# A change to a kernel

A Trainium2 kernel in Tile. Each change is traced through the code before it is run; then its result is given, and at the end why.

## The inputs

From the reference program:

~~~python
kernel_name = 'mk_seq_postln_d4_jaxref_r8_66d21c'
~~~

The reference program's inputs, by name, type and shape:

~~~text
L0_attn_tokens: float32 [8, 256, 128]
L0_attn_norm_w: float32 [128]
L0_attn_a: float32 [16, 64, 64]
L0_attn_b: float32 [16, 8, 64]
L0_attn_c: float32 [16, 64, 8]
L0_attn_skip: float32 [16, 8]
L0_attn_w_out: float32 [128, 128]
L0_attn_b_out: float32 [128]
L0_ffn_router_w: float32 [8, 128]
L0_ffn_w1: float32 [8, 128, 256]
L0_ffn_w2: float32 [8, 256, 128]
L1_attn_latent_queries: float32 [1, 64, 16, 8]
L1_attn_W_k: float32 [128, 128]
L1_attn_W_v: float32 [128, 128]
L1_attn_W_g: float32 [1024, 128]
L1_attn_W_p: float32 [128, 128]
L1_ffn_gate_w: float32 [64, 128]
L1_ffn_gate_bias: float32 [64]
L1_ffn_eg_w: float32 [64, 64, 128]
L1_ffn_eu_w: float32 [64, 64, 128]
L1_ffn_ed_w: float32 [64, 128, 64]
L1_ffn_sg_w: float32 [128, 128]
L1_ffn_su_w: float32 [128, 128]
L1_ffn_sd_w: float32 [128, 128]
L2_attn_Wq: float32 [128, 128]
L2_attn_Wk: float32 [128, 128]
L2_attn_Wv: float32 [128, 256]
L2_attn_Wg: float32 [128, 256]
L2_attn_Wgk: float32 [128, 4]
L2_attn_bgk: float32 [4]
L2_attn_Wo: float32 [256, 128]
L2_attn_gnorm_w: float32 [64]
L2_ffn_router_w: float32 [160, 128]
L2_ffn_expert_bias: float32 [160]
L2_ffn_w_gate: float32 [160, 64, 128]
L2_ffn_w_down: float32 [160, 128, 64]
L2_ffn_w_gate_shared: float32 [64, 128]
L2_ffn_w_down_shared: float32 [128, 64]
L3_attn_ln1_w: float32 [6, 128]
L3_attn_ln1_b: float32 [6, 128]
L3_attn_wq: float32 [6, 128, 128]
L3_attn_wk: float32 [6, 128, 128]
L3_attn_wv: float32 [6, 128, 128]
L3_attn_wo: float32 [6, 128, 128]
L3_attn_bo: float32 [6, 128]
L3_attn_ln2_w: float32 [6, 128]
L3_attn_ln2_b: float32 [6, 128]
L3_attn_w1: float32 [6, 128, 512]
L3_attn_w2: float32 [6, 512, 128]
L3_ffn_router_prob: float32 [4, 256, 4]
L3_ffn_norm_w: float32 [128]
L3_ffn_norm_b: float32 [128]
L3_ffn_q_w: float32 [128, 128]
L3_ffn_q_b: float32 [128]
L3_ffn_k_w: float32 [128, 128]
L3_ffn_k_b: float32 [128]
L3_ffn_v_w: float32 [128, 128]
L3_ffn_v_b: float32 [128]
L3_ffn_o_w: float32 [128, 128]
L3_ffn_o_b: float32 [128]
~~~

## The kernel

This version passes the check below. Parts that the changes do not touch are left out, as marked.

~~~python
from contextlib import ExitStack
import numpy as np
import concourse.bass as bass
import concourse.tile as tile
from concourse import mybir
from concourse.masks import make_identity
from concourse._compat import with_exitstack
F32 = mybir.dt.float32
I32 = mybir.dt.int32
U32 = mybir.dt.uint32
AF = mybir.ActivationFunctionType
ALU = mybir.AluOpType
AX = mybir.AxisListType
P = 128
B, T, D = 8, 256, 128
NT = B * T
NG = 4
GT = NT // NG
HT = NT // 2
TILE, BLOCK = 64, 8
EXPERTS, TOP = 160, 8
NEG = -1.0e30
class Lane:
    def __init__(self, tc, ctx, i):
        self.i = i
        self.small = ctx.enter_context(tc.tile_pool(name=f"small{i}", bufs=3))
        self.ps = ctx.enter_context(tc.tile_pool(name=f"ps_{i}", bufs=2, space=bass.MemoryType.PSUM))
        self.work = None
@with_exitstack
def tile_post_ln_blocks(ctx: ExitStack, tc: tile.TileContext, I, out: bass.AP):
    nc = tc.nc
    V, S, G, PE = nc.vector, nc.scalar, nc.gpsimd, nc.tensor
    const = ctx.enter_context(tc.tile_pool(name="const", bufs=1))
    lanes = [Lane(tc, ctx, i) for i in range(2)]
    norms = [ctx.enter_context(tc.tile_pool(name=f"norm{g}", bufs=2)) for g in range(NG)]
    xs = [ctx.enter_context(tc.tile_pool(name=f"xs{g}", bufs=2)) for g in range(NG)]
    dram = ctx.enter_context(tc.tile_pool(name="dram", bufs=1, space=bass.MemoryType.DRAM))
    def bank(pool):
        return pool.tile([P, 512], F32, tag=pool.name, name=pool.name)
    def quarters(t):
        return t.rearrange("p (a b) -> p a b", b=P)
    def load(pool, key, tag=None):
        ap = I[key]
        t = pool.tile(list(ap.shape), F32, tag=tag or key, name=tag or key)
        nc.sync.dma_start(out=t, in_=ap)
        return t
    def load_row(pool, key):
        n = I[key].shape[1]
        t = pool.tile([P, n], F32, tag=key, name=key)
        nc.sync.dma_start(out=t, in_=I[key].partition_broadcast(P))
        return t
    ident = const.tile([P, P], F32, tag="ident", name="ident")
    make_identity(nc, ident)
    magic = const.tile([P, 16], U32, tag="magic", name="magic")
    V.memset(magic, 0x5F3759E0)
    ones = const.tile([P, 160], F32, tag="ones", name="ones")
    V.memset(ones, 1.0)
    def bc_last(ap, n):
        return ap.unsqueeze(len(ap.shape)).to_broadcast(list(ap.shape) + [n])
    def inv_sqrt(pool, var, n, eps, scale=1.0):
        def t(tag, dt=F32):
            return pool.tile([P, n], dt, tag=f"{tag}{n}", name=tag)
# ... lines 63 to 76 left out
    def normalize(g, dst, src, eps=1e-5):
        st = norms[g].tile([P, 4, 6], F32, tag="bn_st", name="bn_st")
        mv = norms[g].tile([P, 4, 2], F32, tag="bn_mv", name="bn_mv")
# ... lines 80 to 83 left out
        off = norms[g].tile([P, 2], F32, tag="bn_off", name="bn_off")
# ... lines 85 to 93 left out
    def transpose4(src, pool):
        ps = quarters(bank(pool))
        for j in range(4):
            PE.transpose(ps[:, j, :], src[:, j, :], ident)
        return ps
    x, xT = [None] * NG, [None] * NG
    acc = [None] * NG
    def tokens(g, src):
        t = xs[g].tile([P, 4, D], F32, tag="x", name="x")
        normalize(g, t, src)
        return t
    def transposed(ln, g, src):
        t = xtp[g].tile([P, GT], F32, tag="xT", name="xT")
        S.copy(quarters(t), transpose4(src, ln.ps))
        return t
    def mixed(ln, g, src):
        x[g] = tokens(g, src)
        xT[g] = transposed(ln, g, x[g])
    def close(ln, g):
        y = xs[g].tile([P, GT], F32, tag="x", name="y")
        V.tensor_tensor(y, acc[g], xT[g], ALU.add)
        x[g] = tokens(g, transpose4(quarters(y), ln.ps))
        xT[g] = transposed(ln, g, x[g])
    def l0_attn(x):
        TB = 16
        cols = [slice(32 * c, 32 * c + 32) for c in range(4)]
        sides = [slice(0, 64), slice(64, 128)]
        with ExitStack() as es:
            wp = es.enter_context(tc.tile_pool(name="l0w", bufs=1))
            wk = es.enter_context(tc.tile_pool(name="l0k", bufs=2))
# ... lines 124 to 132 left out
            xnT = wp.tile([P, T // 2, 2, B], F32, tag="xnT", name="xnT")
            xd = wp.tile([P, T // 2, 2, 2, B], F32, tag="xd", name="xd")
            outsT = wp.tile([P, B, T], F32, tag="outsT", name="outsT")
            states = []
            for h in range(2):
                states.append([])
                for k in range(2):
                    t = wp.tile([P, TB * 4 * 32 + 8], F32, tag=f"st{h}{k}", name=f"st{h}{k}")
                    (V if h else G).memset(t, 0.0)
                    states[h].append(t)
            for g in range(NG):
                sq = wk.tile([P, 4, D], F32, tag="sq", name="sq")
                G.tensor_tensor(out=sq, in0=x[g], in1=x[g], op=ALU.mult)
                ms = lanes[g % 2].small.tile([P, 4], F32, tag="ms", name="ms")
                V.tensor_reduce(ms, sq, AX.X, ALU.add)
                r = inv_sqrt(norms[g], ms, 4, 1e-4, 1.0 / D)
                xs = wk.tile([P, 4, D], F32, tag="xs", name="xs")
# ... lines 150 to 162 left out
            ps_m = es.enter_context(tc.tile_pool(name="ps_s", bufs=4, space=bass.MemoryType.PSUM))
            HB = TB // 2
            def inputs(n):
# ... lines 166 to 169 left out
                def product(u, h, s, c):
                    return PE.matmul(
                        us[h][sides[c], :, u, s, :, c, :],
                        lhsT=b_sb[:, u, 4 * h + 2 * s + c, :],
                        rhs=xd[:, n // 2 : (n + HB) // 2, u, :, :],
                        start=(u == 0 and s == 0),
                        stop=False,
                        skip_group_check=True,
                    )
# ... lines 179 to 182 left out
                return us, todo
            def outputs(blk):
                st = [states[h][blk % 2][:, : TB * 4 * 32] for h in range(2)]
                st = [t.rearrange("p (t u k e z b) -> p t u k e z b", t=TB // 2, u=2, k=4, e=2, z=2) for t in st]
# ... lines 187 to 190 left out
                def product(u, k, q):
                    return PE.matmul(
                        pm[cols[q], u],
                        lhsT=c_sb[:, u, 2 * q + k, :],
                        rhs=st[q // 2][:, :, u, 2 * (q % 2) + k, :, 1, :],
                        start=(u == 0 and k == 0),
                        stop=(u == 1 and k == 1),
                        skip_group_check=True,
                    )
                def finish():
                    for u in range(2):
                        o = outsT[:, :, blk * TB : (blk + 1) * TB].rearrange("p b (t u) -> p t u b", u=2)[:, :, u]
                        V.scalar_tensor_tensor(o, xnT[:, ts, u], skip, pm[:, u, :, 0], ALU.mult, ALU.add)
                        V.tensor_tensor(o, pm[:, u, :, 1], o, ALU.add)
# ... lines 205 to 211 left out
            def in_turn(m):
                nonlocal last
                if last is not None:
                    behind(m.ins, last, "steps in turn")
                last = m.ins
            outs, finish, ended = [], None, [[], []]
            prev = [states[h][1][:, (TB - 1) * 128 :] for h in range(2)]
            for n in range(T):
# ... lines 220 to 226 left out
                for h in range(2):
# ... lines 228 to 244 left out
                    if t == 0 and blk > 1:
                        tc.add_manual_dep(
# ... lines 247 to 266 left out
            for g in range(NG):
                xb = wk.tile([P, 4, D], F32, tag="sq", name="xb")
# ... lines 269 to 283 left out
    def experts(half, name, units, func, comb_d, rows, gated=False, shared=None, also=None):
# ... lines 285 to 288 left out
        def down(w, h, g, begin, end):
            PE.matmul(acc[g], lhsT=w, rhs=h, start=begin, stop=end, skip_group_check=True)
        def run(u, wg, wu, wd, bc, begin, end):
            for i, g in enumerate(half):
                pg = bank(ps_m)
                PE.matmul(pg, lhsT=wg, rhs=xT[g], start=True, stop=True)
                h = mp.tile([P, GT], F32, tag="h", name="h", bufs=4)
# ... lines 296 to 308 left out
        for u in range(units):
            c = u % chunk
            if c == 0:
                w = []
                for part in ("g", "u", "d") if gated else ("g", "d"):
                    t = mp.tile([P, chunk, P], F32, tag="w" + part, name="w" + part)
                    nc.sync.dma_start(out=t, in_=I[f"{name}_w{part}"][:, u : u + chunk, :])
                    w.append(t)
            if rows(u) != have:
                have = rows(u)
                bc = mp.tile([P, HT], F32, tag="bc", name="bc")
                n = P // len(have)
                for i, e in enumerate(have):
                    nc.sync.dma_start(
                        out=bc[i * n : (i + 1) * n, :], in_=comb_d[e : e + 1, :].partition_broadcast(n)
                    )
            run(
                u, w[0][:, c, :], w[1][:, c, :] if gated else None, w[-1][:, c, :], bc,
                u == 0, u == units - 1 and shared is None,
            )
        if shared is not None:
            run(units, *shared, None, False, True)
        while todo:
            down(*todo.pop(0))
    def l0_experts(half):
        experts(half, "F0", 16, AF.Gelu, comb0[half[0] // 2], lambda u: [u // 2], also=clear)
    def l1_experts(half):
        experts(half, "F1", 32, AF.Silu, comb1[half[0] // 2], lambda u: [2 * u, 2 * u + 1], True, shared1)
    def clear(h, u, i, after):
        n = places // (4 * P)
        at = u * 2 + i
        for b in range(at * n // 32, (at + 1) * n // 32):
            ld = nc.sync.dma_start(
                out=placed[h][b * 4 * P : (b + 1) * 4 * P, :].rearrange("(p c) d -> p c d", c=4),
                in_=zero.unsqueeze(1).to_broadcast([P, 4, D]),
            ).ins
            tc.add_manual_dep(
                ld, after.name, mybir.DependencyInfo(mybir.DependencyClass.Sync, mybir.DependencyReason.DATA),
                reason="behind the scan",
            )
    def to_dram(ln, g, comb_d, cg, n):
        ps = bank(ln.ps)
        for j in range(4):
            PE.transpose(ps[:n, j * P : (j + 1) * P], cg[:, j, :], ident)
        ct = ln.route.tile([P, GT], F32, tag="ct", name="ct")[:n]
        S.copy(ct, ps[:n])
        nc.sync.dma_start(out=comb_d[g // 2][:, (g % 2) * GT : (g % 2 + 1) * GT], in_=ct)
    own_blocks = EXPERTS // BLOCK
    blocks = own_blocks + HT * TOP // TILE // BLOCK
    places = blocks * BLOCK * TILE
    chosen, upto, count, weight = [None] * NG, [None] * NG, [None] * NG, [None] * NG
    row, share, placed_at = [None] * NG, [None] * NG, [None] * NG
    sums = [None] * NG
    placing = [[], []]
    rest = [None]
    piece_of = [None, None]
    def behind(ins, other, why):
        tc.add_manual_dep(
            ins, other.name, mybir.DependencyInfo(mybir.DependencyClass.NoSync, mybir.DependencyReason.DATA), reason=why
        )
    def pause(after):
        m = G.memset(idle, 0.0).ins
        behind(m, after, "a rest between transfers")
        rest[0] = m
    def ranks(ln, g, sel, cg, rk, part):
        n = EXPERTS
        chosen[g], weight[g] = sel, cg
        V.tensor_tensor(part[:, 0, :], sel[:, 0, :], sel[:, 1, :], ALU.add)
        for j in range(2):
            V.tensor_tensor(part[:, j + 1, :], part[:, j, :], sel[:, j + 2, :], ALU.add)
        for h in range(2):
            ps = bank(ln.ps)[:, : 2 * n].rearrange("p (a b) -> p a b", b=n)
            PE.matmul(ps, lhsT=upper, rhs=sel[:, 2 * h : 2 * h + 2, :], start=True, stop=False, skip_group_check=True)
            if h == 0:
                PE.matmul(ps[:, 1, :], lhsT=ones[:, :P], rhs=sel[:, 0, :], start=False, stop=True, skip_group_check=True)
            else:
                PE.matmul(ps, lhsT=ones[:, :P], rhs=part[:, :2, :], start=False, stop=True, skip_group_check=True)
            S.copy(rk[:, 2 * h : 2 * h + 2, :], ps)
        pc = bank(ln.ps)[:, :n]
        PE.matmul(pc, lhsT=ones[:, :P], rhs=part[:, 2, :], start=True, stop=True)
        cnt = pp.tile([P, EXPERTS], F32, tag=f"cnt{g % 2}", name="cnt")
        V.tensor_copy(cnt, pc)
        upto[g], count[g] = rk, cnt
    def plan(half):
        n = EXPERTS
        def t(tag, dt=F32):
            return pp.tile([P, n], dt, tag=tag, name=tag)
        c0, c1 = (count[g] for g in half)
        whole, size, end, jump = t("whole", U32), t("size"), t("end"), t("jump")
        V.tensor_tensor(size, c0, c1, ALU.add)
        V.tensor_scalar(size, size, TILE - 1.0, TILE - 1.0, ALU.add, ALU.max)
        V.tensor_copy(whole, size)
        V.tensor_scalar(whole, whole, 0xFFFFFFFF - (TILE - 1), None, ALU.bitwise_and)
        V.tensor_scalar(size, whole, -float(TILE), 0.0, ALU.add, ALU.max)
        V.tensor_tensor_scan(end, ones, size, 0.0, ALU.mult, ALU.add)
        et = pp.tile([P, 1], F32, tag="et", name="et")
        own = t("own_c")
        V.scalar_tensor_tensor(own, end, tile_at, ones, ALU.is_le, ALU.mult, accum_out=et)
        ei = pp.tile([P, 16], I32, tag="ei", name="ei", bufs=2)
        V.tensor_scalar(et, et, n - 1.0, 16.0, ALU.min, ALU.mult)
        V.tensor_scalar(ei, pieces, et, None, ALU.add)
        V.tensor_tensor(end, end, size, ALU.subtract)
        V.scalar_tensor_tensor(jump, end, TILE * (n - 1.0), first_at, ALU.add, ALU.subtract)
        placing[half[0] // 2] = []
        for g, c in zip(half, (None, c0)):
            place(lanes[g % 2], g, c, jump)
        piece_of[half[0] // 2] = ei
    def lay_out(hf, k, after):
        n = I["F2_w"].shape[1]
        t = gp.tile([P, 8, D], F32, tag="got", name="got").rearrange("p a b -> p (a b)")
        G.indirect_dma_start(t, None, I["F2_w"], bass.IndirectOffsetOnAxis(piece_of[hf][:, k : k + 1], 0))
        behind(nc.sync.dma_start(out=further[hf][:, k * n : (k + 1) * n], in_=t).ins, after, "paced by blocks")
    def place(ln, g, before, jump):
        n, k, h = EXPERTS, TOP, g // 2
        at = upto[g]
        if before is not None:
            V.tensor_tensor(at, at, before.unsqueeze(1).to_broadcast([P, 4, n]), ALU.add)
        far = parts(ln, "gw", n)[0]
        V.scalar_tensor_tensor(
            far, at, float(TILE), jump.unsqueeze(1).to_broadcast([P, 4, n]), ALU.is_gt, ALU.mult
        )
        V.tensor_tensor(at, at, first_at.unsqueeze(1).to_broadcast([P, 4, n]), ALU.add)
        V.tensor_tensor(at, at, far, ALU.add)
        V.tensor_tensor(at, at, chosen[g], ALU.mult)
        p8 = ln.pick.tile([P, 4, 8], F32, tag="p8", name="p8")
        for j in range(4):
            V.max(out=p8[:, j, :], in_=at[:, j, :])
        p, q, rw = (ln.pick.tile([P, 4, k], U32, tag=f"pl{i}", name=f"pl{i}") for i in range(3))
        V.tensor_scalar(p, p8[:, :, :k], -1.0, None, ALU.add)
        V.tensor_scalar(rw, p, P - 1, 2, ALU.bitwise_and, ALU.logical_shift_left)
        V.tensor_scalar(q, p, 7, 3, ALU.logical_shift_right, ALU.bitwise_and)
        V.tensor_tensor(rw, rw, q, ALU.bitwise_or)
        V.tensor_scalar(p, p, 0xFFFFFFFF - (TILE * BLOCK - 1), None, ALU.bitwise_and)
        V.tensor_tensor(rw, rw, p, ALU.bitwise_or)
        row[g] = rw
        for j in range(4):
            for c in range(k):
                i = G.indirect_dma_start(
                    placed[h][:, :], bass.IndirectOffsetOnAxis(rw[:, j, c : c + 1], 0), x[g][:, j, :], None
                ).ins
                group = f"place{h}"
                if placing[h]:
                    tc.declare_no_dep(i, group=group, reason="no two tokens have the same row")
                tc.add_to_no_dep_group(group, i)
                placing[h].append(i)
                if rest[0] is not None:
                    behind(i, rest[0], "a rest between transfers")
                pause(i)
        placed_at[g] = at, p8
    def shares(ln, g):
        n, k = EXPERTS, TOP
        at, p8 = placed_at[g]
        w8 = ln.pick.tile([P, 4, 8], F32, tag="w8", name="w8")
        junk = ln.pick.tile([P, n], F32, tag="junk", name="junk", bufs=1)
        for j in range(4):
            for c in range(k):
                V.scalar_tensor_tensor(
                    junk, at[:, j, :], p8[:, j, c : c + 1], weight[g][:, j, :], ALU.is_equal, ALU.mult,
                    accum_out=w8[:, j, c : c + 1],
                )
        share[g] = w8
    def shared(ln, g):
        wg, wd = shared2
        m = wd.shape[0]
        h_ = silu2(ln.pick, m, bank(ln.ps), wg, xT[g])
        py = quarters(bank(ln.ps))
        for j in range(4):
            PE.matmul(py[:, j, :], lhsT=h_[:, j * P : (j + 1) * P], rhs=wd, start=True, stop=True)
        y = xs[g].tile([P, 4, D], F32, tag="x", name="yb")
        V.scalar_tensor_tensor(y, py, 0.5, x[g], ALU.mult, ALU.add)
        sums[g] = y
    def silu2(pool, m, ps, w, src):
        ps = ps[:m]
        PE.matmul(ps, lhsT=w, rhs=src, start=True, stop=True)
        t = pool.tile([P, GT], F32, tag="sh", name="sh", bufs=1)[:m]
        S.activation(t, ps, AF.Tanh, scale=0.5)
        V.scalar_tensor_tensor(t, t, 1.0, ps, ALU.add, ALU.mult)
        return t
    def routed_experts(half):
        hf = half[0] // 2
        n = TILE
        for blk in range(blocks):
            rows = slice(blk * BLOCK * TILE, (blk + 1) * BLOCK * TILE)
            xb = sp.tile([P, 4, D], F32, tag="xb", name="xb")
            ld = nc.sync.dma_start(out=xb, in_=placed[hf][rows, :].rearrange("(p c) d -> p c d", c=4)).ins
            for i in placing[hf]:
                tc.add_manual_dep(
                    ld, i.name, mybir.DependencyInfo(mybir.DependencyClass.Sync, mybir.DependencyReason.DATA),
                    reason="rows of the block",
                )
            if blk < 16:
                lay_out(hf, blk, ld)
            w = sp.tile([P, BLOCK * 2 * TILE], F32, tag="w", name="w")
            wg = w[:, : BLOCK * n].rearrange("p (i c) -> p i c", c=n)
            wd = w[:, BLOCK * n :].rearrange("p (i c) -> p i c", c=D)
            if blk < own_blocks:
                es = slice(blk * BLOCK, (blk + 1) * BLOCK)
                nc.sync.dma_start(out=wg, in_=I["F2_wg"][:, es, :])
                nc.sync.dma_start(out=wd, in_=I["F2_wd"][:, es.start // 2 : es.stop // 2, :])
            else:
                at = (blk - own_blocks) * BLOCK
                f = further[hf][at : at + BLOCK, :]
                nc.sync.dma_start(out=wg, in_=f[:, : P * n].rearrange("i (p c) -> p i c", c=n))
                f = f[:, P * n :].rearrange("(i e) (r c) -> e r i c", e=2, c=D)
                for e in range(2):
                    nc.sync.dma_start(out=wd[e * n : (e + 1) * n], in_=f[e])
            xg = sp.tile([P, GT], F32, tag="xg", name="xg")
            V.tensor_copy(quarters(xg), transpose4(xb, ps_m))
            h = sp.tile([P, GT // 2], F32, tag="h", name="h")
            pg = bank(ps_m)[:, : GT // 2]
            pt = pg.rearrange("p (a b) -> p a b", b=n)
            for i in range(BLOCK):
                PE.matmul(
                    pt[i % 2 * n : (i % 2 + 1) * n, i // 2, :],
                    lhsT=wg[:, i, :], rhs=xg[:, i * n : (i + 1) * n], start=True, stop=True,
                )
            S.activation(h, pg, AF.Tanh, scale=0.5)
            V.scalar_tensor_tensor(h, h, 1.0, pg, ALU.add, ALU.mult)
            h = h.rearrange("p (a b) -> p a b", b=n)
            po = quarters(bank(ps_o))
            for i in range(BLOCK):
                k = slice(i % 2 * n, (i % 2 + 1) * n)
                PE.matmul(po[k, i // 2, :], lhsT=h[k, i // 2, :], rhs=wd[k, i // 2, :], start=True, stop=True)
            ob = sp.tile([P, 4, D], F32, tag="ob", name="ob")
            S.copy(ob, po)
            S.dma_start(out=made[hf][rows, :].rearrange("(p c) d -> p c d", c=4), in_=ob)
    def gather(ln, g):
        y = sums[g]
        for j in range(4):
            got = gp.tile([P, 8, D], F32, tag="got", name="got")
            for c in range(TOP):
                i = G.indirect_dma_start(
                    got[:, c, :], None, made[g // 2][:, :], bass.IndirectOffsetOnAxis(row[g][:, j, c : c + 1], 0)
                ).ins
                behind(i, rest[0], "a rest between transfers")
                pause(i)
            for c in range(TOP):
                V.scalar_tensor_tensor(
                    y[:, j, :], got[:, c, :], share[g][:, j, c : c + 1], y[:, j, :], ALU.mult, ALU.add
                )
        x[g] = tokens(g, y)
    def top_k(ln, dst, vals, work, n, k):
        m8 = ln.small.tile([P, 8], F32, tag="m8", name="m8")
        w2 = ln.pick.tile([P, 168], F32, tag="m_rep", name="m_rep", bufs=2)[:, : n + 8 - k]
        V.max(out=m8, in_=work)
        if k < 8:
            V.memset(m8[:, k:], NEG)
        V.match_replace(out=w2, in_to_replace=m8, in_values=work, imm_value=2.0 * NEG)
        V.tensor_tensor(dst, vals, w2[:, :n], ALU.not_equal)
        return m8
    def logits_of(ln, g, w, n):
        ps = bank(ln.ps)[:, : 4 * n].rearrange("p (a b) -> p a b", b=n)
        for j in range(4):
            PE.matmul(ps[:, j, :], lhsT=xT[g][:, j * P : (j + 1) * P], rhs=w, start=True, stop=True)
        return ps
    def route_tile(ln, n, tag):
        return ln.route.tile([P, 264], F32, tag=tag, name=tag)[:, : 4 * n].rearrange("p (a b) -> p a b", b=n)
    def parts(ln, tag, *sizes):
        t = ln.work.tile([P, sum(4 * n for n in sizes)], F32, tag=tag, name=tag)
        at, out = 0, []
        for n in sizes:
            out.append(t[:, at : at + 4 * n].rearrange("p (a b) -> p a b", b=n))
            at += 4 * n
        return out
    def divide(ln, sel, n, eps, scale):
        sm = ln.small.tile([P, 4], F32, tag="sm", name="sm")
        V.tensor_reduce(sm, sel, AX.X, ALU.add)
        if eps:
            V.tensor_scalar(sm, sm, eps, None, ALU.add)
        V.reciprocal(sm, sm)
        if scale != 1.0:
            V.tensor_scalar(sm, sm, scale, None, ALU.mult)
        V.tensor_tensor(sel, sel, bc_last(sm, n), ALU.mult)
    def l0_route(ln, g):
        lg, sel, ex = route_tile(ln, 14, "r1"), route_tile(ln, 8, "r2"), route_tile(ln, 8, "r3")
        ps = logits_of(ln, g, router0, 8)
        V.memset(lg[:, :, 8:], NEG)
        V.tensor_copy(lg[:, :, :8], ps)
        for j in range(4):
            m8 = top_k(ln, sel[:, j, :], lg[:, j, :8], lg[:, j, :], 8, 2)
            V.tensor_scalar(ex[:, j, :], lg[:, j, :8], m8[:, 0:1], None, ALU.subtract)
        S.activation(ex, ex, AF.Exp)
        V.tensor_tensor(ex, ex, sel, ALU.mult)
        divide(ln, ex, 8, 0.0, 1.0)
        to_dram(ln, g, comb0, ex, 8)
    def l1_route(ln, g):
# ... lines 595 to 597 left out
        gs = ln.small.tile([P, 4, 12], F32, tag="gs", name="gs")
        V.memset(gs[:, :, 8:], NEG)
        V.tensor_reduce(gs[:, :, :8], sc.rearrange("p a (g e) -> p a g e", e=8), AX.X, ALU.max)
        gm = ln.small.tile([P, 4, 8], F32, tag="gm", name="gm")
# ... lines 602 to 634 left out
    def l1_attn(es):
        H, L = 16, 64
        sc = 1.0 / np.sqrt(8.0)
        wp = es.enter_context(tc.tile_pool(name="a1w", bufs=1))
        for ln in lanes:
            ln.work = es.enter_context(tc.tile_pool(name=f"a1k{ln.i}", bufs=1))
# ... lines 641 to 644 left out
        def run(ln, g):
            wk = ln.work
            kT = wk.tile([P, 4, L], F32, tag="kT", name="kT")
            vs = wk.tile([P, 2, D], F32, tag="vs", name="vs")
            pT = wk.tile([P, 2, 8, P], F32, tag="pT", name="pT")
            xa = wk.tile([P, 4, L], F32, tag="xa", name="xa")
# ... lines 651 to 654 left out
            t = wk.tile([P, 4, L], F32, tag="rope", name="rope")
# ... lines 656 to 667 left out
            for jj in range(4):
# ... lines 669 to 672 left out
                s = wk.tile([P, 8, L], F32, tag="s", name="s", bufs=2)
# ... lines 674 to 676 left out
                m = ln.small.tile([P, 8], F32, tag="m", name="m")
# ... lines 678 to 680 left out
                z = ln.small.tile([P, 8], F32, tag="z", name="z")
# ... lines 682 to 689 left out
            xb = wk.tile([P, 4, D], F32, tag="s", bufs=2, name="xb")
            wT = wk.tile([P, GT], F32, tag="s", bufs=2, name="wT")
            for b in range(2):
                at = wk.tile([P, 8, D], F32, tag="at", name="at")
# ... lines 694 to 698 left out
                gT = wk.tile([P, 8, T], F32, tag="gT", name="gT")
                for h in range(2):
                    i = 2 * b + h
                    gs = wk.tile([P, H, L], F32, tag="gs", name="gs", bufs=2)
                    m = ln.small.tile([P, H], F32, tag="gm", name="gm")
# ... lines 704 to 713 left out
                    z = ln.small.tile([P, H], F32, tag="gz", name="gz")
# ... lines 715 to 732 left out
    def l2_attn(es):
        H, DK, DV = 4, 32, 64
        wp = es.enter_context(tc.tile_pool(name="a2w", bufs=1))
        for ln in lanes:
            ln.work = es.enter_context(tc.tile_pool(name=f"a2k{ln.i}", bufs=1))
# ... lines 738 to 741 left out
        def run(ln, g):
            wk, small = ln.work, ln.small
            qT = wk.tile([P, GT], F32, tag="qT", name="qT")
            kT = wk.tile([P, GT], F32, tag="kT", name="kT")
            z = small.tile([P, 4, H], F32, tag="z", name="z")
# ... lines 747 to 749 left out
            e = small.tile([P, 4, H], F32, tag="e", name="e")
# ... lines 751 to 756 left out
            zb = wk.tile([P, 4, H, P], F32, tag="zb", name="zb")
# ... lines 758 to 763 left out
            ncum = small.tile([P, 4, H], F32, tag="ncum", name="ncum")
# ... lines 765 to 769 left out
            vs = wk.tile([P, 4, H * DV], F32, tag="vs", name="vs")
            gw = wk.tile([P, 4, H, DV], F32, tag="gw", name="gw")
# ... lines 772 to 778 left out
            xb = wk.tile([P, 4, D], F32, tag="xb", name="xb")
            oTs = []
            for b in range(2):
                c0, c1 = b * T, b * T + P
                decs = []
                for h in range(H):
# ... lines 785 to 787 left out
                    dec = wk.tile([P, 3 * P], F32, tag="dec", name="dec", bufs=5)
# ... lines 789 to 808 left out
                o = wk.tile([P, 8, DV], F32, tag="o", name="o", bufs=2)
                po = po.rearrange("p (a d) -> p a d", d=DV)
                S.activation(o, po, AF.Square)
                ms = small.tile([P, 8], F32, tag="ms", name="ms")
# ... lines 813 to 816 left out
                oT = wk.tile([P, 4, P], F32, tag="oT", name="oT", bufs=2)
# ... lines 818 to 830 left out
    def l3_attn(es):
        H, DH, DEPTH = 8, 16, 6
        wp = es.enter_context(tc.tile_pool(name="a3w", bufs=1))
# ... lines 834 to 837 left out
        def normed(ln, g, src, k, i):
            zn = ln.work.tile([P, 4, D], F32, tag="zn", name="zn")
            normalize(g, zn, src)
            t = ln.work.tile([P, GT], F32, tag="nT", name="nT")
            S.activation(
                quarters(t), transpose4(zn, ln.ps), AF.Identity,
                bias=lnp[k + "_b"][:, i : i + 1], scale=lnp[k + "_w"][:, i : i + 1],
            )
            return t
        def layer(ln, g, y, i, wqv, wkk, wo, w1, w2):
            wk, small = ln.work, ln.small
            nT = normed(ln, g, y, "ln1", i)
            qs = wk.tile([P, 4 * H, DH], F32, tag="qs", name="qs")
            vs = wk.tile([P, 4, D], F32, tag="vs", name="vs")
            for hf in range(2):
# ... lines 853 to 858 left out
                m = small.tile([P, 2 * H], F32, tag="qm", name="qm")
# ... lines 860 to 863 left out
            z = small.tile([P, 4 * H], F32, tag="qz", name="qz")
# ... lines 865 to 869 left out
            ek = wk.tile([P, 2, T], F32, tag="ek", name="ek")
            nm = small.tile([P, 2], F32, tag="nm", name="nm")
            kz = small.tile([P, 2], F32, tag="kz", name="kz")
# ... lines 873 to 879 left out
            ks = wk.tile([P, 4, D], F32, tag="ks", name="ks")
            S.copy(ks, transpose4(ek.rearrange("p b (t c) -> p (b t) c", c=P), ln.ps))
            qT = wk.tile([P, GT], F32, tag="qT", name="qT")
            S.copy(quarters(qT), transpose4(qs.rearrange("p (j h) d -> p j (h d)", h=H), ln.ps))
            pc = quarters(bank(ln.ps))
            cx = wk.tile([P, 2, D], F32, tag="cx", name="cx")
# ... lines 886 to 898 left out
            aT = wk.tile([P, GT], F32, tag="zn", name="aT")
# ... lines 900 to 903 left out
            y1 = wk.tile([P, 4, D], F32, tag="y1", name="y1")
# ... lines 905 to 907 left out
            hT = wk.tile([P, 4, GT], F32, tag="hT", name="hT")
# ... lines 909 to 920 left out
            y2 = wk.tile([P, 4, D], F32, tag="y2", name="y2")
            V.tensor_tensor(y2, po, y1, ALU.add)
            return y2
        def run(half):
            for g in half:
                lanes[g].work = es.enter_context(tc.tile_pool(name=f"a3k{g}", bufs=1))
            return lambda: layers(half)
        def layers(half):
            y = {g: x[g] for g in half}
            for i in range(DEPTH):
                for g in half:
                    y[g] = layer(lanes[g], g, y[g], i, *w[i])
            for g in half:
                ln = lanes[g]
                xb = ln.work.tile([P, 4, D], F32, tag="zn", name="xb")
                V.tensor_tensor(xb, y[g], x[g], ALU.add)
                x[g] = tokens(g, xb)
        return run
    def l3_ffn(es):
        H, DH, SEG = 8, 16, 64
        width = [D >> e for e in range(4)]
        sc = D**-0.5
        wp = es.enter_context(tc.tile_pool(name="f3w", bufs=1))
# ... lines 944 to 947 left out
        for ln in lanes[:2]:
            ln.vals = wp.tile([P, 4, H, 32], F32, tag=f"vs{ln.i}", name=f"vs{ln.i}")
            G.memset(ln.vals, 1.0)
            ln.maxima = wp.tile([P, 2, 2, 2, 4, 32], F32, tag=f"mx{ln.i}", name=f"mx{ln.i}")
            G.memset(ln.maxima, 0.0)
            lanes[ln.i + 2].vals, lanes[ln.i + 2].maxima = ln.vals, ln.maxima
        ob = wp.tile([P, 2, D], F32, tag="ob", name="ob")
# ... lines 955 to 960 left out
        def run(ln, g, banks):
            wk = ln.work
            turn = [0]
            def score():
                turn[0] += 1
                return bank(banks[turn[0] % len(banks)])
            zn = wk.tile([P, 4, D], F32, tag="zn", name="zn")
            normalize(g, zn, x[g])
            nT = wk.tile([P, GT], F32, tag="nT", name="nT")
            S.activation(quarters(nT), transpose4(zn, ln.ps), AF.Identity, bias=nb, scale=nw)
            nT = nT.rearrange("p (b e c) -> p b e c", b=2, e=4)
            qk = wk.tile([P, 2, 2, GT], F32, tag="hT", name="qk")
# ... lines 973 to 996 left out
            at = wk.tile([P, 4, D], F32, tag="qs", name="at")
# ... lines 998 to 1009 left out
            for b in range(2):
# ... lines 1011 to 1015 left out
                oT = wk.tile([P, 2, T], F32, tag="ek", name="oT")
                for r in range(2):
# ... lines 1018 to 1023 left out
                    for j in range(4):
                        ex = wk.tile([P, 2, T], F32, tag=("vs", "ks", "qT", "y2")[j], name="ex")
# ... lines 1026 to 1028 left out
                    for t in range(2):
                        for j in range(4):
# ... lines 1031 to 1033 left out
                            )
                    S.copy(oT[:, r, :], po)
                pz = transpose4(oT.rearrange("p r (i c) -> p (r i) c", c=P), ln.ps)
                pz = pz.rearrange("p (r i) (j c) -> p r i j c", r=2, c=32)
                z = ln.small.tile([P, 2, 2, 4], F32, tag="qz", name="z")
                V.reciprocal(z, pz[:, :, :, :, DH])
                for r in range(2):
                    V.tensor_tensor(
                        at[:, 2 * b : 2 * b + 2, 64 * r : 64 * r + 64].rearrange("p i (j d) -> p i j d", d=DH),
                        pz[:, r, :, :, :DH], bc_last(z[:, r, :, :], DH), ALU.mult,
                    )
            aT = wk.tile([P, 4, P], F32, tag="nT", name="aT")
            S.copy(aT, transpose4(at, ln.ps))
            py = quarters(bank(ln.ps))
            xb = wk.tile([P, 4, D], F32, tag="y1", name="xb")
            for t in range(2):
# ... lines 1050 to 1055 left out
                for s in range(2):
                    m, sp = width[2 * t + s], slice(s * SEG, (s + 1) * SEG)
                    for b in range(2):
                        PE.matmul(pyt[sp, b, :m], lhsT=aT[:m, 2 * b + t, sp], rhs=wo[:m, :m], start=True, stop=True)
                    V.tensor_tensor(xbt[sp, :, :m], pyt[sp, :, :m], xbt[sp, :, :m], ALU.add)
            xn = tokens(g, xb)
            nc.sync.dma_start(out=out[g * GT : (g + 1) * GT, :].rearrange("(j p) d -> p j d", p=P), in_=xn)
        return run
    first, second = (0, 1), (2, 3)
    def stage(run, route, half):
        for g in half:
            ln = lanes[g % 2]
            close(ln, g)
            run(ln, g)
            route(ln, g)
    def gathers(half):
        for g in half:
            gather(lanes[g % 2], g)
    with ExitStack() as moe:
        mw = moe.enter_context(tc.tile_pool(name="moe_s", bufs=1, side="right"))
        pp = moe.enter_context(tc.tile_pool(name="plan", bufs=1, side="right"))
        xtp = [moe.enter_context(tc.tile_pool(name=f"xtp{g}", bufs=1, side="right")) for g in range(NG)]
        for ln in lanes:
            ln.pick = moe.enter_context(tc.tile_pool(name=f"pick{ln.i}", bufs=2, side="right"))
        first_at = mw.tile([P, EXPERTS], F32, tag="first_at", name="first_at")
        G.iota(first_at, pattern=[[TILE, EXPERTS]], base=0, channel_multiplier=0, allow_small_or_imprecise_dtypes=True)
        pieces = mw.tile([P, 16], F32, tag="pieces", name="pieces")
        G.iota(pieces, pattern=[[1, 16]], base=0, channel_multiplier=0, allow_small_or_imprecise_dtypes=True)
        comb0 = [dram.tile([8, HT], F32, tag=f"comb0{h}", name=f"comb0{h}") for h in range(2)]
        comb1 = [dram.tile([64, HT], F32, tag=f"comb1{h}", name=f"comb1{h}") for h in range(2)]
        idle = mw.tile([P, 832], F32, tag="idle", name="idle")
        x0 = []
        with ExitStack() as es:
            xp = es.enter_context(tc.tile_pool(name="x0", bufs=NG))
            for g in range(NG):
                x0.append(xp.tile([P, 4, D], F32, tag="x0", name="x0"))
                nc.sync.dma_start(
                    out=x0[g], in_=I["x"][g * GT : (g + 1) * GT, :].rearrange("(j p) d -> p j d", p=P)
                )
            router0, router1, router2 = (load(mw, k) for k in ("F0_router", "F1_gate_w", "F2_router"))
            upper, tile_at = load(mw, "upper"), load(mw, "tile_at")
            bias1, bias2 = load_row(mw, "F1_gate_bias"), load_row(mw, "F2_bias")
            shared1 = tuple(load(mw, k) for k in ("F1_sg", "F1_su", "F1_sd"))
            shared2 = load(mw, "F2_sg"), load(mw, "F2_sd")
            zero = mw.tile([P, D], F32, tag="zero", name="zero")
            V.memset(zero, 0.0)
            l0_attn(x0)
        placed = [dram.tile([places, D], F32, tag=f"placed{h}", name=f"placed{h}") for h in range(2)]
        made = [dram.tile([places, D], F32, tag=f"made{h}", name=f"made{h}") for h in range(2)]
        further = [dram.tile([P, P * P], F32, tag=f"further{h}", name=f"further{h}") for h in range(2)]
        ps_m, ps_o = (
            moe.enter_context(tc.tile_pool(name=k, bufs=2, space=bass.MemoryType.PSUM)) for k in ("ps_m", "ps_o")
        )
        sp = moe.enter_context(tc.tile_pool(name="sp", bufs=2, side="right"))
        gp = moe.enter_context(tc.tile_pool(name="got", bufs=2, side="right"))
        es = moe.enter_context(ExitStack())
        with ExitStack() as dense:
            mp = dense.enter_context(tc.tile_pool(name="moe", bufs=2, side="right"))
            for ln in lanes:
                ln.route = dense.enter_context(tc.tile_pool(name=f"route{ln.i}", bufs=1, side="right"))
            for g in range(NG):
                l0_route(lanes[g % 2], g)
            l0_experts(first)
            run = l1_attn(es)
            stage(run, l1_route, first)
            l0_experts(second)
            stage(run, l1_route, second)
            l1_experts(first)
            es.close()
            run = l2_attn(es)
            stage(run, l2_route, first)
            plan(first)
            l1_experts(second)
        routed_experts(first)
        for g in first:
            shares(lanes[g % 2], g)
        stage(run, l2_route, second)
        plan(second)
        gathers(first)
        es.close()
        layers = l3_attn(ctx)
        run = layers(first)
        routed_experts(second)
        for g in second:
            shares(lanes[g % 2], g)
        gathers(second)
    lanes += [Lane(tc, ctx, i) for i in (2, 3)]
    last = l3_ffn(ctx)
    run()
    for g in first:
        last(lanes[g], g, [lanes[0].ps, lanes[1].ps])
    layers(second)()
    for g in second:
        last(lanes[g], g, [lanes[g].ps, lanes[g % 2].ps])
def _layout(d):
    a = {k: np.asarray(v) for k, v in d.items()}
    f = np.float32
    o = {"x": a["L0_attn_tokens"].reshape(NT, D)}
    stacks = [
        [[4 * q + h for h in pair] for q in range(4) for pair in order]
        for order in (((0, 1), (2, 3)), ((0, 2), (1, 3)))
    ]
    za = np.zeros((2, 64, 2, 8, 64), f)
    zb = np.zeros((16, 8, 2, 8, 64), f)
    zc = np.zeros((2, 64, 2, 8, 4, 8), f)
    zd = np.zeros((16, 8, 2, 2), f)
    for u in range(2):
        for i, stack in enumerate(stacks[u]):
            for e, h in enumerate(stack):
                za[e, :, u, i, :] = a["L0_attn_a"][h]
                zb[h, :, u, i, :] = a["L0_attn_b"][h]
                zc[e, :, 1 - u, i, h % 4, :] = a["L0_attn_c"][h]
                zd[h, :, u, e] = a["L0_attn_norm_w"].reshape(16, 8)[h]
    o["L0_a"] = za.reshape(P, 2, 8, 64)
    o["L0_b"] = zb.reshape(P, 2, 8, 64)
    o["L0_c"] = zc.reshape(P, 2, 8, 32)
    o["L0_norm_d"] = zd.reshape(P, 4)
    o["L0_norm_w"] = a["L0_attn_norm_w"].reshape(P, 1)
    o["L0_skip"] = a["L0_attn_skip"].reshape(P, 1)
    o["L0_w_outT"] = a["L0_attn_w_out"].T
    o["L0_b_out"] = a["L0_attn_b_out"].reshape(1, D)
    def rows_of(w):
        return w.reshape(-1, P, w.shape[-1]).transpose(1, 0, 2)
    o["F0_router"] = a["L0_ffn_router_w"].T
    o["F0_wg"] = a["L0_ffn_w1"].transpose(1, 0, 2).reshape(P, 16, P)
    o["F0_wd"] = rows_of(a["L0_ffn_w2"].reshape(-1, D))
    wk = a["L1_attn_W_k"]
    o["A1_wk"] = wk.T
    o["A1_wks"] = wk.reshape(64, 2, D)[:, ::-1].reshape(D, D).T
    o["A1_wv"], o["A1_wg"], o["A1_wp"] = (a["L1_attn_W_" + k].T for k in "vgp")
    z = np.zeros((16, 8, 8, 2, 64), f)
    for h in range(16):
        z[h, :, h // 2, h % 2, :] = a["L1_attn_latent_queries"][0, :, h, :].T
    o["A1_q"] = z.reshape(P, 8, P)
    inv = f(1.0) / f(10000.0) ** (np.arange(0, 8, 2, dtype=f) / f(8))
    pos = (128 * np.arange(2)[:, None] + np.arange(64)[None]).astype(f)
    ang = pos[None] * inv[(np.arange(P) % 8) // 2][:, None, None]
    o["A1_cos"] = np.cos(ang).astype(f)
    o["A1_sin"] = (np.sin(ang) * np.where(np.arange(P) % 2, 1, -1)[:, None, None]).astype(f)
    lat = np.arange(P)
    o["A1_cmask"] = np.where(np.arange(64)[None] <= lat[:, None] % 64, 0, NEG).astype(f)
    o["A1_bmask"] = (
        (2 * np.arange(8)[None, :, None] + lat[:, None, None] // 64) == lat[None, None, :] // 8
    ).astype(f)
    o["F1_gate_w"] = a["L1_ffn_gate_w"].T
    o["F1_gate_bias"] = a["L1_ffn_gate_bias"].reshape(1, 64)
    for k in "gu":
        o["F1_w" + k] = a[f"L1_ffn_e{k}_w"].reshape(-1, D).T.reshape(P, 32, P)
    o["F1_wd"] = rows_of(a["L1_ffn_ed_w"].transpose(0, 2, 1).reshape(-1, D))
    o["F1_sg"], o["F1_su"], o["F1_sd"] = (a[f"L1_ffn_{k}_w"].T for k in ("sg", "su", "sd"))
    w, d = a["L2_ffn_w_gate"].transpose(0, 2, 1), a["L2_ffn_w_down"].transpose(0, 2, 1)
    o["F2_wg"], o["F2_wd"] = w.transpose(1, 0, 2), d.reshape(-1, P, D).transpose(1, 0, 2)
    o["F2_w"] = np.concatenate([w.reshape(160, -1), d.reshape(160, -1)], 1).reshape(160 * 16, P * 8)
    o["F2_router"] = a["L2_ffn_router_w"].T
    o["F2_bias"] = a["L2_ffn_expert_bias"].reshape(1, 160)
    o["F2_sg"] = a["L2_ffn_w_gate_shared"].T
    o["F2_sd"] = a["L2_ffn_w_down_shared"].T
    o["upper"] = np.triu(np.ones((P, P), f))
    o["tile_at"] = (TILE * np.arange(P, dtype=f)).reshape(P, 1)
    o["A2_wq"], o["A2_wk"], o["A2_wgk"] = (a["L2_attn_" + k] for k in ("Wq", "Wk", "Wgk"))
    o["A2_wvg"] = np.concatenate([a["L2_attn_Wv"], a["L2_attn_Wg"]], 1)
    o["A2_bgk"] = a["L2_attn_bgk"].reshape(1, 4)
    o["A2_gnorm"] = np.tile(a["L2_attn_gnorm_w"], 2).reshape(P, 1)
    o["A2_wo"] = rows_of(a["L2_attn_Wo"])
    later = np.arange(T)[None] >= np.arange(P)[:, None]
    o["A2_tri"] = later.astype(f)
    o["A2_mask"] = np.where(later, 0, NEG).astype(f)
    for k in ("ln1_w", "ln1_b", "ln2_w", "ln2_b"):
        o["A3_" + k] = a["L3_attn_" + k].T
    o["A3_bo"] = a["L3_attn_bo"].reshape(1, -1)
    o["A3_hmask"] = (lat[:, None] // 16 == lat[None] // 16).astype(f)
    for i in range(6):
        o[f"A3_wqv{i}"] = np.concatenate([a["L3_attn_wq"][i], a["L3_attn_wv"][i]], 1)
        for k in ("wk", "wo", "w1"):
            o[f"A3_{k}{i}"] = a["L3_attn_" + k][i]
        o[f"A3_w2{i}"] = rows_of(a["L3_attn_w2"][i])
    def spread(w):
        z = np.zeros(w.shape[:-1] + (2, 4, 32), w.dtype)
        z[..., :16] = w.reshape(w.shape[:-1] + (2, 4, 16))
        return z.reshape(w.shape[:-1] + (2, P))
    for k in "qk":
        o["F3_" + k] = spread(a[f"L3_ffn_{k}_w"].T)
        o[f"F3_{k}b"] = spread(a[f"L3_ffn_{k}_b"]).T.copy()
    o["F3_kb"][16::32] = 1.0
    o["F3_v"], o["F3_o"] = a["L3_ffn_v_w"].T, a["L3_ffn_o_w"].T
    o["F3_vb"], o["F3_ob"] = (a[f"L3_ffn_{k}_b"].reshape(1, D) for k in "vo")
    o["F3_norm_w"], o["F3_norm_b"] = (a[f"L3_ffn_norm_{k}"].reshape(P, 1) for k in "wb")
    return {k: np.ascontiguousarray(v) for k, v in o.items()}
def kernel(**inputs):
    import concourse.bacc as _bacc
# ... lines 1246 to 1249 left out
    for name, a in _layout(inputs).items():
        arrays[f"in_{name}_dram"] = a
        args[name] = nc.dram_tensor(
            f"in_{name}_dram", a.shape, mybir.dt.from_np(a.dtype), kind="ExternalInput"
        ).ap()
    out = nc.dram_tensor("out_0_dram", (NT, D), F32, kind="ExternalOutput").ap()
# ... lines 1256 to 1260 left out
~~~

## The check

Each version is built for the chip and then run in the instruction-level simulator with its race detector on. The run must end, and the outputs must be finite and agree with the reference within bounds. A version can fail by a data race, a semaphore race, a deadlock, NaN or inf, wrong values, a read of memory that it has not written, or a refusal by the build. The simulator fills memory that was never written with NaN and refuses most reads of bytes that still belong to an earlier tile. Tile gives a tile its slot at its first write; tiles of one tag take their slots in the order in which the code first writes them, while other ready work may be reordered; a deadlock over slots is found when the kernel is built.

## Change 1, to the kernel above

~~~diff
--- before.py
+++ after.py
@@ -361,15 +361,16 @@
     sums = [None] * NG
     placing = [[], []]
     rest = [None]
-    piece_of = [None, None]
+    tile_of = [None, None]
     def behind(ins, other, why):
         tc.add_manual_dep(
             ins, other.name, mybir.DependencyInfo(mybir.DependencyClass.NoSync, mybir.DependencyReason.DATA), reason=why
         )
     def pause(after):
-        m = G.memset(idle, 0.0).ins
-        behind(m, after, "a rest between transfers")
-        rest[0] = m
+        for _ in range(3):
+            after, last = G.memset(idle, 0.0).ins, after
+            behind(after, last, "a rest between transfers")
+        rest[0] = after
     def ranks(ln, g, sel, cg, rk, part):
         n = EXPERTS
         chosen[g], weight[g] = sel, cg
@@ -404,20 +405,17 @@
         et = pp.tile([P, 1], F32, tag="et", name="et")
         own = t("own_c")
         V.scalar_tensor_tensor(own, end, tile_at, ones, ALU.is_le, ALU.mult, accum_out=et)
-        ei = pp.tile([P, 16], I32, tag="ei", name="ei", bufs=2)
-        V.tensor_scalar(et, et, n - 1.0, 16.0, ALU.min, ALU.mult)
-        V.tensor_scalar(ei, pieces, et, None, ALU.add)
+        V.tensor_scalar(et, et, n - 1.0, None, ALU.min)
+        pe = bank(lanes[0].ps)[:1, :P]
+        PE.transpose(pe, et, ident)
+        ei = pp.tile([1, P], I32, tag="ei", name="ei", bufs=2)
+        V.tensor_copy(ei, pe)
         V.tensor_tensor(end, end, size, ALU.subtract)
         V.scalar_tensor_tensor(jump, end, TILE * (n - 1.0), first_at, ALU.add, ALU.subtract)
         placing[half[0] // 2] = []
+        tile_of[half[0] // 2] = ei
         for g, c in zip(half, (None, c0)):
             place(lanes[g % 2], g, c, jump)
-        piece_of[half[0] // 2] = ei
-    def lay_out(hf, k, after):
-        n = I["F2_w"].shape[1]
-        t = gp.tile([P, 8, D], F32, tag="got", name="got").rearrange("p a b -> p (a b)")
-        G.indirect_dma_start(t, None, I["F2_w"], bass.IndirectOffsetOnAxis(piece_of[hf][:, k : k + 1], 0))
-        behind(nc.sync.dma_start(out=further[hf][:, k * n : (k + 1) * n], in_=t).ins, after, "paced by blocks")
     def place(ln, g, before, jump):
         n, k, h = EXPERTS, TOP, g // 2
         at = upto[g]
@@ -496,39 +494,32 @@
                     ld, i.name, mybir.DependencyInfo(mybir.DependencyClass.Sync, mybir.DependencyReason.DATA),
                     reason="rows of the block",
                 )
-            if blk < 16:
-                lay_out(hf, blk, ld)
-            w = sp.tile([P, BLOCK * 2 * TILE], F32, tag="w", name="w")
-            wg = w[:, : BLOCK * n].rearrange("p (i c) -> p i c", c=n)
-            wd = w[:, BLOCK * n :].rearrange("p (i c) -> p i c", c=D)
+            w = sp.tile([P, BLOCK, 3 * n], F32, tag="w", name="w")
             if blk < own_blocks:
-                es = slice(blk * BLOCK, (blk + 1) * BLOCK)
-                nc.sync.dma_start(out=wg, in_=I["F2_wg"][:, es, :])
-                nc.sync.dma_start(out=wd, in_=I["F2_wd"][:, es.start // 2 : es.stop // 2, :])
+                nc.sync.dma_start(out=w, in_=I["F2_own"][:, blk * BLOCK : (blk + 1) * BLOCK, :])
             else:
                 at = (blk - own_blocks) * BLOCK
-                f = further[hf][at : at + BLOCK, :]
-                nc.sync.dma_start(out=wg, in_=f[:, : P * n].rearrange("i (p c) -> p i c", c=n))
-                f = f[:, P * n :].rearrange("(i e) (r c) -> e r i c", e=2, c=D)
-                for e in range(2):
-                    nc.sync.dma_start(out=wd[e * n : (e + 1) * n], in_=f[e])
+                es = nc.values_load_multi_w_load_instructions(
+                    tile_of[hf][:, at : at + BLOCK], engines=[mybir.EngineType.SP], min_val=0, max_val=EXPERTS - 1,
+                    skip_runtime_bounds_check_because="the numbers are held between 0 and the last expert",
+                )[1]
+                for i, e in enumerate(es):
+                    nc.sync.dma_start(
+                        out=w[:, i, :], in_=I["F2_w"][bass.ds(e, 1), :, :].rearrange("e p c -> p (e c)")
+                    )
             xg = sp.tile([P, GT], F32, tag="xg", name="xg")
             V.tensor_copy(quarters(xg), transpose4(xb, ps_m))
-            h = sp.tile([P, GT // 2], F32, tag="h", name="h")
-            pg = bank(ps_m)[:, : GT // 2]
-            pt = pg.rearrange("p (a b) -> p a b", b=n)
+            pg = bank(ps_m)
             for i in range(BLOCK):
-                PE.matmul(
-                    pt[i % 2 * n : (i % 2 + 1) * n, i // 2, :],
-                    lhsT=wg[:, i, :], rhs=xg[:, i * n : (i + 1) * n], start=True, stop=True,
-                )
-            S.activation(h, pg, AF.Tanh, scale=0.5)
-            V.scalar_tensor_tensor(h, h, 1.0, pg, ALU.add, ALU.mult)
-            h = h.rearrange("p (a b) -> p a b", b=n)
+                at = slice(i * n, (i + 1) * n)
+                PE.matmul(pg[:, at], lhsT=w[:, i, : 2 * n], rhs=xg[:, at], start=True, stop=True)
+            S.activation(xg, pg, AF.Tanh, scale=0.5)
+            V.scalar_tensor_tensor(xg, xg, 1.0, pg, ALU.add, ALU.mult)
             po = quarters(bank(ps_o))
             for i in range(BLOCK):
-                k = slice(i % 2 * n, (i % 2 + 1) * n)
-                PE.matmul(po[k, i // 2, :], lhsT=h[k, i // 2, :], rhs=wd[k, i // 2, :], start=True, stop=True)
+                at, k = slice(i * n, (i + 1) * n), slice(i % 2 * n, (i % 2 + 1) * n)
+                for s in (slice(0, n), slice(n, 2 * n)):
+                    PE.matmul(po[k, i // 2, s], lhsT=xg[s, at], rhs=w[s, i, 2 * n :], start=True, stop=True)
             ob = sp.tile([P, 4, D], F32, tag="ob", name="ob")
             S.copy(ob, po)
             S.dma_start(out=made[hf][rows, :].rearrange("(p c) d -> p c d", c=4), in_=ob)
@@ -1079,11 +1070,9 @@
             ln.pick = moe.enter_context(tc.tile_pool(name=f"pick{ln.i}", bufs=2, side="right"))
         first_at = mw.tile([P, EXPERTS], F32, tag="first_at", name="first_at")
         G.iota(first_at, pattern=[[TILE, EXPERTS]], base=0, channel_multiplier=0, allow_small_or_imprecise_dtypes=True)
-        pieces = mw.tile([P, 16], F32, tag="pieces", name="pieces")
-        G.iota(pieces, pattern=[[1, 16]], base=0, channel_multiplier=0, allow_small_or_imprecise_dtypes=True)
         comb0 = [dram.tile([8, HT], F32, tag=f"comb0{h}", name=f"comb0{h}") for h in range(2)]
         comb1 = [dram.tile([64, HT], F32, tag=f"comb1{h}", name=f"comb1{h}") for h in range(2)]
-        idle = mw.tile([P, 832], F32, tag="idle", name="idle")
+        idle = mw.tile([P, 176], F32, tag="idle", name="idle")
         x0 = []
         with ExitStack() as es:
             xp = es.enter_context(tc.tile_pool(name="x0", bufs=NG))
@@ -1102,7 +1091,6 @@
             l0_attn(x0)
         placed = [dram.tile([places, D], F32, tag=f"placed{h}", name=f"placed{h}") for h in range(2)]
         made = [dram.tile([places, D], F32, tag=f"made{h}", name=f"made{h}") for h in range(2)]
-        further = [dram.tile([P, P * P], F32, tag=f"further{h}", name=f"further{h}") for h in range(2)]
         ps_m, ps_o = (
             moe.enter_context(tc.tile_pool(name=k, bufs=2, space=bass.MemoryType.PSUM)) for k in ("ps_m", "ps_o")
         )
@@ -1204,8 +1192,9 @@
     o["F1_wd"] = rows_of(a["L1_ffn_ed_w"].transpose(0, 2, 1).reshape(-1, D))
     o["F1_sg"], o["F1_su"], o["F1_sd"] = (a[f"L1_ffn_{k}_w"].T for k in ("sg", "su", "sd"))
     w, d = a["L2_ffn_w_gate"].transpose(0, 2, 1), a["L2_ffn_w_down"].transpose(0, 2, 1)
-    o["F2_wg"], o["F2_wd"] = w.transpose(1, 0, 2), d.reshape(-1, P, D).transpose(1, 0, 2)
-    o["F2_w"] = np.concatenate([w.reshape(160, -1), d.reshape(160, -1)], 1).reshape(160 * 16, P * 8)
+    d = d.reshape(160, 64, 2, 64).transpose(0, 2, 1, 3).reshape(160, P, 64)
+    o["F2_w"] = np.concatenate([w, w, d], 2)
+    o["F2_own"] = o["F2_w"].transpose(1, 0, 2)
     o["F2_router"] = a["L2_ffn_router_w"].T
     o["F2_bias"] = a["L2_ffn_expert_bias"].reshape(1, 160)
     o["F2_sg"] = a["L2_ffn_w_gate_shared"].T
~~~

### Trace

1. Hunks in order.
- `piece_of` becomes `tile_of`; `pause` issues three chained `G.memset(idle, 0.0)`.
- `plan`: `et` is clamped to 159, transposed into a `lanes[0].ps` bank `[:1, :P]`, copied to `ei` `[1, 128]` I32 (bufs=2); `lay_out` goes, with its tag `got` tiles and writes to `further`.
- `routed_experts`: `w` is `[P, 8, 192]`; further blocks load expert numbers into SP registers and fetch `F2_w` by `bass.ds`; the gate product fills a whole `ps_m` bank; the activation overwrites `xg`; the down product is two matmuls per tile into `po` (`ps_o`).
- `pieces` and `further` removed; `idle` shrinks to 176 columns.
- `_layout`: `F2_w` `[160, 128, 192]`, `F2_own` its transpose.

2. Counts. `own_blocks` = 20, `HT * TOP // TILE // BLOCK` = 1024·8/64/8 = 16, `blocks` = 36. Further tiles: 16·8 = 128, one per partition of `et`. blk 20 reads `ei[:, 0:8]`, blk 28 `[64:72]`, blk 35 `[120:128]`. All inside the 128 columns.

3. The index path. `et[p]` counts experts whose `end` ≤ 64·p; it lies in 0..160 and `ALU.min` with 159.0 holds it in range, matching `max_val=EXPERTS - 1`. `PE.transpose(pe, et, ident)` takes `[128, 1]` fp32 to `[1, 128]` fp32 in PSUM. `V.tensor_copy(ei, pe)` reads PSUM, writes int32 to SBUF; small whole numbers convert exactly. The bank is released after that copy. `tile_of[...] = ei` is set in `plan`, before `routed_experts` of the same half; two halves use the two slots of `ei`. The register load reads `ei` after V wrote it, a tile dependency. The factor 16 and `pieces` go together with the 16-piece row layout they served.

4. Layout. The old code used `wg[:, i, :]` as `[128, 64]` and a down weight of 64 rows by 128, so `w` is `[160, 128, 64]` and `d` `[160, 64, 128]`. New `d2[e, s·64 + r, c] = d[e, r, s·64 + c]`. Columns 0:64 and 64:128 of `F2_w` hold `w` twice, 128:192 hold `d2`. `F2_own[:, blk*8 : blk*8+8, :]` is `[128, 8, 192]`, the shape of the tile. For a further tile, `e p c -> p (e c)` with e of size 1 gives `[128, 192]` into `w[:, i, :]`. Eight DMAs write all eight slices before TensorE reads them.

5. Gate product. `lhsT=w[:, i, :128]`, `rhs=xg[:, i*64:(i+1)*64]` gives `[128, 64]` into `pg[:, at]`: i=0 columns 0:64, i=7 columns 448:512. The bank is fully written; partitions 0–63 and 64–127 hold the same hidden values. Each matmul has `start=True`, which clears bits, not data, and nothing accumulates. All use 128 rows, so they share one row tile. `S.activation(xg, pg, ...)` overwrites `xg` only after reading `pg`, which needs the matmuls that read `xg`; that order is a tracked write-after-read. The V op has one PSUM input, `pg`.

6. Down product, values. For s = 0:64: `lhsT=xg[0:64, at]` (hidden by tokens), `rhs=w[0:64, i, 128:192]` = `d[e, :, 0:64]`, output `po[k, i//2, 0:64]`. For s = 64:128: the copy of the hidden values on partitions 64–127 against `d[e, :, 64:128]`, output columns 64:128. Operand start partitions match. The arithmetic equals the old product, and the row placement `po[k, i // 2]` is unchanged.

7. Down product, PSUM. Do two row tiles write one bank and quadrant together? All 16 matmuls write the single bank `po`. The row tile follows the start partition of `lhsT`/`rhs`, the column tile the start partition of the output.
- i=0, s=0: rows 0–63, output partitions 0–63, fp32 columns 0:64.
- i=0, s=64: rows 64–127, output partitions 0–63, columns 64:128.
- i=1: rows 0–63 then 64–127, output partitions 64–127.
- i=7: the same pair on partitions 64–127, columns 384:448 and 448:512.

So consecutive matmuls come from different row tiles and write quadrants 0–1 (or 2–3) of the same bank. The Trainium skill, "TensorE: Matmul & The Clock Gate", states that matmuls in distinct row groups run concurrently, starting about 4 ns apart; start and end stay in program order, but the spans overlap. The Trainium skill, "PSUM — Partial Sum Buffer", states that different row tiles may not access the same bank at once, that software must synchronise them, that a different address in the same bank and quadrant still collides, and that this case raises the collision error at four or more fp32 columns; here there are 64.

What orders the pair? Both are TensorE instructions; Tile gives them queue order only, and that is not enough across row tiles. The columns are disjoint, and no wait or explicit drain is added. The old loop differed exactly here: `po[k, ...]`, `h[k, ...]` and `wd[k, ...]` used the same `k`, so row tile 0 wrote only partitions 0–63 and row tile 64 only partitions 64–127, never one quadrant from two row tiles. The change breaks that pairing. Finding: an unordered pair of TensorE writes to one bank and quadrant, in every block from blk 0 of `routed_experts(first)`.

8. Removed waits. `lay_out` carried "paced by blocks" and the `further` write-then-read edge; both served tensors that no longer exist. Tag `got` is now written only in `gather`, two slots, each released after its eight V reads.

9. `pause`. The tuple assignment makes each memset follow the previous instruction; `rest[0]` is the third. All are GpSimd, each core writing its own partitions of `idle`, and nothing reads it. The edges point backwards in code order, so they form no cycle.

10. Space. `w` grows from 4096 to 6144 bytes per partition, +4096 over two slots; tag `h` in `sp` goes, −2048; `idle` falls from 3328 to 704 bytes, −2624; `ei` grows from 2·64 to 2·512, +896; `pieces` −64. Net about +256 bytes. The total cannot be formed, as pools of the attention stages are left out. PSUM bank count is unchanged.

11. Registers. Each further block loads eight SP registers, 32 such blocks in all. If the scheduler hoists the loads ahead of their DMAs, many are live at once; the Trainium skill does not say how many SP holds. A refusal on that ground is possible but not shown by the printed lines.

12. Weighing. Indices, layout and arithmetic hold (steps 2–6). The row-tile collision of step 7 is present on every schedule, in each block, and is a PSUM bank conflict between accesses that nothing orders. A build refusal, over registers, the slim space margin, or a builder check of the same conflict, would come earlier but is only possible. The forecast is a data race at the two down matmuls into `po`.

Verdict before the run: it fails with a data race (chance of passing: 22 in 100).

### Result

The version failed with a data race.

~~~text
PsumBankConflict: PSUM bank conflict (core 0): PE WRITE(ps_o_9419) and the earlier PE WRITE(ps_o_9419) both use PSUM bank 6, partitions 0-31, and nothing orders them: the earlier instruction is PE instruction #4182 and engine PE is only synchronized with PE instructions through #4174. PSUM collision: two Tensor Engine matmuls from different row tiles (stationary operands at SBUF partitions 0 and 64, tiling mode 64x64) write the same PSUM bank quadrant (partitions 0-63 and 0-63) without ordering. The PE array runs different row tiles of one tiling mode concurrently; on trn2 this is NRT error 1004 (PSUM_COLLISION) at 4 or more fp32 columns per matmul and silently wrong sums at 1-2 columns.
Prior Instruction I-9420 :  PE Matmult wait:S[DVE_49]>=1704 out=[dt.float32@ps_o_9419_set:[[512, 64], [1, 64]]] in=[dt.float32@w_9399_set+128:[[1536, 64], [1, 64]], dt.float32@xg_9401_set:[[512, 64], [1, 64]]] start_tensor_calc=True stop_tensor_calc=True tile_size=(64, 64) tile_position=(0, 0) 
Current Instruction I-9421 :  PE Matmult out=[dt.float32@ps_o_9419_set+64:[[512, 64], [1, 64]]] in=[dt.float32@w_9399_set+98432:[[1536, 64], [1, 64]], dt.float32@xg_9401_set+32768:[[512, 64], [1, 64]]] start_tensor_calc=True stop_tensor_calc=True tile_size=(64, 64) tile_position=(64, 0) 
~~~

## Trying a fix

Step 7 found this fault. The prior instruction I-9420 is the `slice(0, n)` product at `tile_position=(0, 0)`, the current I-9421 the `slice(n, 2 * n)` product at `(64, 0)`; both write `ps_o_9419`, bank 6. The repair tried here gives each row tile its own bank.

~~~diff
--- before.py
+++ after.py
@@ -516,11 +516,13 @@
             S.activation(xg, pg, AF.Tanh, scale=0.5)
             V.scalar_tensor_tensor(xg, xg, 1.0, pg, ALU.add, ALU.mult)
-            po = quarters(bank(ps_o))
+            po = [quarters(bank(pool)) for pool in (ps_o, ps_m)]
+            halves = (slice(0, n), slice(n, 2 * n))
             for i in range(BLOCK):
                 at, k = slice(i * n, (i + 1) * n), slice(i % 2 * n, (i % 2 + 1) * n)
-                for s in (slice(0, n), slice(n, 2 * n)):
-                    PE.matmul(po[k, i // 2, s], lhsT=xg[s, at], rhs=w[s, i, 2 * n :], start=True, stop=True)
+                for t, s in zip(po, halves):
+                    PE.matmul(t[k, i // 2, s], lhsT=xg[s, at], rhs=w[s, i, 2 * n :], start=True, stop=True)
             ob = sp.tile([P, 4, D], F32, tag="ob", name="ob")
-            S.copy(ob, po)
+            for t, s in zip(po, halves):
+                S.copy(ob[:, :, s], t[:, :, s])
             S.dma_start(out=made[hf][rows, :].rearrange("(p c) d -> p c d", c=4), in_=ob)
     def gather(ln, g):
~~~

Rows 0–63 now write only the `ps_o` bank and rows 64–127 only the `ps_m` bank; each copy reads exactly the columns written. A block takes three `ps_m` tiles through two slots, but the transposed block and `pg` are released before the third is needed, so no deadlock follows and no bank is added. The remaining risk is a fault later in the run, in the register-indexed weight transfers or the second half, which the conflict hid. Chance of passing: 80 in 100.

The patched version passed the check.

The pass confirms the build, a run without a race and values within bounds; it was not run on a chip. The patch cures the fault: each row tile writes its own bank, and the layout, register loads and full gate product stay. It gives up slack in `ps_m`, which now serves three tiles a block through two slots, and splits one copy into two. A bank for each row tile is one repair, not the only one: an explicit wait between the two row tiles' writes would meet the rule too.

## Why change 1 failed

The rule is in the message: two row tiles of one tiling mode may not write one bank quadrant unordered, even at disjoint columns. A chip would meet the fault too, since 64 columns is above the four from which the message gives error 1004. Before the change one slice `k` chose the output partitions and those of `h` and `wd`, so each row tile kept to its own quadrants.

The trace in hindsight. The forecast was right. Step 7 decided it, and its first pair, i=0 with s=0 then s=64, is the pair that failed.

The failing version was built and simulated, so the build refusals left open in steps 10 to 12 (space, SP registers, a builder check) did not occur. Step 10 rested on left-out pools and said so; step 11 was a guess about hoisted register loads. The patched version keeps those loads, `ei`, `pause`, the 6144-byte `w`, the layout and the gate product, so its pass supports steps 2 to 5, 8 and 9 in the simulator. It also supports the values of step 6, since the products are the same and only the bank of the second one differs. No run showed a second fault.

To carry over. When matmuls into one PSUM bank take operands that start at different SBUF partitions from one matmul to the next, list for each its operand start partition and its output quadrants. Two row tiles of one tiling mode must not write one bank quadrant unordered, even at disjoint columns; separate PSUM tiles or separate output quadrants avoid it.
